# A change to a kernel

A Trainium2 kernel in raw Bass. Each change is traced through the code before it is run; then its result is given, and at the end why.

## The inputs

From the reference program:

~~~python
kernel_name = 'mk_gnn_ffn_d1_gnn_r32_8a2679'
~~~

The reference program's inputs, by name, type and shape:

~~~text
x: float32 [3125, 256]
src: int32 [53125]
dst: int32 [53125]
L0_gnn_W: float32 [256, 256]
L0_ffn_router_w: float32 [8, 256]
L0_ffn_w1: float32 [8, 256, 256]
L0_ffn_b1: float32 [8, 256]
L0_ffn_w2: float32 [8, 256, 256]
L0_ffn_b2: float32 [8, 256]
~~~

## The kernel

This version passes the check below. Parts that the changes do not touch are left out, as marked.

~~~python
import concourse.bass as bass
from concourse import mybir
from contextlib import ExitStack
F32 = mybir.dt.float32
F16 = mybir.dt.float16
BF16 = mybir.dt.bfloat16
I32 = mybir.dt.int32
U32 = mybir.dt.uint32
ALU = mybir.AluOpType
ACT = mybir.ActivationFunctionType
AXX = mybir.AxisListType.X
P = 128
def gnn_moe(nc, x, src, dst, W, router_w, w1, b1, w2, b2, out):
    N, D = x.shape
    E = src.shape[0]
    NE = router_w.shape[0]
    KD = D // P
    NT = -(-N // P)
    NP = NT * P
    FULL = N // P
    TAIL = N - FULL * P
    GROUP = 16
    GPT = P // GROUP
    NG = NT * GPT
    J = 3
    WIN = J * P
    COLS = GROUP * NT
    BT = 5
    NB = NT // BT
    HG = NG // 2
    EC = 104
    EQ = 4
    NCH = EC * EQ
    EP = NCH * P
    TAB = EP + 4 * P
    PADNODE = NP
    PADVAL = float(PADNODE * NP + PADNODE)
    MAXR = -(-EP // WIN)
    RING = 4
    EPS = 1e-5
    CONSTS = 14
    assert NT % BT == 0 and NB % 2 == 1 and EP >= E and KD == 2 and NT * P == NP
    ctx = ExitStack()
    with ctx:
        def sb(name, shape, dt):
            return ctx.enter_context(nc.sbuf_tensor(name, shape, dt))
        def sem(name):
            return ctx.enter_context(nc.semaphore(name))
        X = sb("X", [P, NT, D], F32)
        identf = sb("identf", [P, P], F32)
        identh = sb("identh", [P, P], F16)
        WT = sb("WT", [P, KD, D], F32)
        rs = sb("rs", [P, NT], F32)
        deg = sb("deg", [P, NT], F32)
        stats = sb("stats", [P, NT, 6], F32)
        mean = sb("mean", [P, NT], F32)
        rstd = sb("rstd", [P, NT], F32)
        lt1 = sb("lt1", [P, NT], F32)
        lt2 = sb("lt2", [P, NT], F32)
        xn = sb("xn", [P, 5, D], F32)
        xT = sb("xT", [P, 5, KD, P], F32)
        Wsb = xT[:, 0:KD, :, :].rearrange("p h k n -> p h (k n)")
        ARENA = 57600
        arena = sb("arena", [P, ARENA], F16)
        lowhot = arena[:, 0:P * NCH].rearrange("p (j c) -> p j c", c=NCH)
        AT = arena[:, 0:2 * NT * BT * P].rearrange("p (s a k c) -> p s a k c", s=2, a=NT, k=BT)
        o = 2 * NT * BT * P
        H = arena[:, o:o + 3 * NT * D].bitcast(BF16).rearrange("p (s t d) -> p s t d", s=3, t=NT)
        o += 3 * NT * D
        CNT = arena[:, o:o + NT * P].rearrange("p (a d) -> p a d", a=NT)
        assert o + NT * P <= ARENA and P * NCH <= ARENA
        x2T = arena[:, 0:2 * KD * NP].bitcast(F32).rearrange("p (k n) -> p k n", k=KD)
# ... lines 73 to 76 left out
        o += 2 * 2 * KD * D
        w2s = arena[:, o:o + 2 * 2 * KD * D].bitcast(F32).rearrange("p (s k n) -> p s k n", s=2, k=KD)
        assert o + 2 * 2 * KD * D <= ARENA
        SECOND = 45600
        second = sb("second", [P, SECOND // 2], F16)
        def lay(base, first, end):
            at = [first]
            def piece(rows, shape, dt):
                n = 1
                for d in shape:
                    n *= d
                size = n * (2 if dt == F16 else 4)
                v = base[0:rows, at[0] // 2:(at[0] + size) // 2]
                at[0] += size
                assert at[0] <= end
                v = v if dt == F16 else v.bitcast(dt)
                if len(shape) == 2:
                    v = v.rearrange("p (a b) -> p a b", b=shape[1])
                if len(shape) == 3:
                    v = v.rearrange("p (a b c) -> p a b c", b=shape[1], c=shape[2])
                return v
            return piece
# ... lines 99 to 112 left out
        keytabf = early(P, [NT, GROUP], F32)
        kcmp = early(1, [MAXR], F32)
        late = lay(second, 0, SECOND)
        hf = late(P, [5, D], F32)
        hself = late(P, [5, D], F32)
        aggs = late(P, [5, D], F32)
        hotlow = late(P, [RING, J, P], F16)
        hotkey = late(P, [RING, J, COLS], F16)
        winI = late(P, [J, NG], I32)
        lowwI = late(P, [J, NG], I32)
        keywI = late(P, [J, NG], I32)
        wrows = late(P, [2, WIN], F32)
        lowk = late(P, [J, NG], F32)
        key = late(P, [J, NG], F32)
        hres = late(P, [D], F32)
        tail = lay(arena, 2 * P * NCH, 2 * ARENA)
        rowm = tail(1, [NCH], F32)
        rowp = tail(1, [NCH], F32)
# ... lines 131 to 161 left out
        roundsI = sb("roundsI", [1, 1], I32)
# ... lines 163 to 165 left out
        iotah = sb("iotah", [P, P], F16)
        ones = sb("ones", [1, P], F32)
        zerosh = sb("zerosh", [P, P], F16)
        rw = sb("rw", [NE, D], F32)
        rwT = sb("rwT", [P, KD, NE], F32)
        b1s = sb("b1s", [NE, D], F32)
        b1T = sb("b1T", [P, KD, NE], F32)
        iota8 = sb("iota8", [P, NT, NE], F32)
        lt3 = sb("lt3", [P, NT], F32)
        done = sb("done", [1, 1], F32)
        bank = [ctx.enter_context(nc.psum_tensor(f"bank{i}", [P, 512], F32)) for i in range(8)]
        edge_table = nc.dram_tensor("edge_table", [TAB, 1], F32, kind="Internal").ap()
# ... lines 178 to 180 left out
        s_w = sem("small_weights_loaded")
# ... lines 182 to 193 left out
        s_rounds = sem("rounds_ready")
# ... lines 195 to 198 left out
        s_rs = sem("degree_scale_ready")
# ... lines 200 to 203 left out
        s_xn = sem("normalised_rows_ready")
        s_tr = sem("row_transposes_in_psum")
        s_xT = sem("row_transposes_copied")
        s_h = sem("features_in_psum")
        s_hc = sem("features_copied")
        s_hsplit = sem("features_split")
        s_p = sem("pool_chain")
        s_idx = sem("window_starts_ready")
        s_wg = sem("windows_gathered")
        s_wt = sem("windows_in_psum")
# ... lines 214 to 220 left out
        s_ac = sem("aggregates_copied")
        s_aa = sem("aggregates_added")
        s_b1e = sem("pair_biases_ready")
        s_window = sem("window_starts_seen")
        s_lg1 = sem("tile_logits_in_psum")
        s_round_end = sem("round_done")
        s_hf = sem("scaled_features_ready")
        s_vr = sem("vector_chain_in_rounds")
        s_stat = sem("tile_statistics_done")
        s_x2 = sem("normalised_rows_kept")
# ... lines 231 to 247 left out
        HR = 5
        CB = 2
        TB = 2
        AR = 5
        TPR = NT * BT
        AGR = NB * NT
        AB = NT // BT
        assert AB == BT == 5 and GPT == 8
        FREE_Y = 2 * BT
        HALFC = BT * P // 2
        AFTER_GROUP = {3: 0, 5: 1, 7: 2}
        AFTER_BATCH = {1: 3, 3: 4}
        EARLIER = [4, 0, 0, 0, 1]
        def half_slot(q):
            return bank[4 + q % 4][:, 0:D]
        def row_slot(q):
            return bank[q][:, 0:D]
        def feat_slot(q):
            return bank[q][:, D:2 * D]
        def blocks(eng, r, step):
            with eng.Fori(0, BT) as k:
                step(r, k, 0, 0, None, None)
            with eng.Fori(0, (NB - 1) // 2) as i:
                for odd in range(2):
                    with eng.Fori(0, BT) as k:
                        step(r, k, i * 2 + (1 + odd), 1 - odd, i * 2 + odd, odd)
            with eng.Fori(0, BT) as k:
                step(r, k, None, None, NB - 1, 0)
        @block.sync
        def _(sp):
            whole = E // (EQ * P)
            rest = E - whole * EQ * P
            sp.wait_ge(s_pad, 3)
            for ten, dram in ((edst, dst), (esrc, src)):
                v = dram[0:whole * EQ * P].rearrange("(p c) -> p c", c=EQ * P)
                sp.dma_start(ten[0:96, :], v[0:96, :]).then_inc(s_edges, 16)
                sp.dma_start(ten[96:whole, :], v[96:whole, :]).then_inc(s_edges, 16)
                sp.dma_start(ten[whole:whole + 1, 0:rest],
                             dram[whole * EQ * P:E].rearrange("(p c) -> p c", p=1)).then_inc(s_edges, 16)
            sp.dma_start(Wsb, W.rearrange("(h p) c -> p h c", p=P)).then_inc(s_w, 16)
            sp.dma_start(rw[:], router_w).then_inc(s_w, 16)
            sp.dma_start(b1s[:], b1).then_inc(s_w, 16)
            for a in range(0, FULL, 6):
                sp.dma_start(X[:, a:a + 6, :],
                             x[a * P:(a + 6) * P, :].rearrange("(t p) c -> p t c", p=P)).then_inc(s_x, 16)
            cut = TAIL // 16 * 16
            sp.dma_start(X[0:cut, FULL, :], x[FULL * P:FULL * P + cut, :]).then_inc(s_x, 16)
            sp.dma_start(X[cut:TAIL, FULL, :], x[FULL * P + cut:N, :]).then_inc(s_x, 16)
            sp.wait_ge(s_val, 1)
            sp.wait_ge(s_const, 1)
            tab = edge_table.rearrange("n o -> (n o)")
            sp.dma_start(tab[0:EP].rearrange("(p c) -> p c", c=EQ * P), eval_[:]).then_inc(s_table, 16)
            sp.dma_start(tab[EP:TAB].rearrange("(p c) -> p c", p=1), padrow[:]).then_inc(s_table, 16)
            def load_expert(e, slot):
                for ten, dram in ((w1s, w1), (w2s, w2)):
                    sp.dma_start(ten[:, slot, :, :], dram[bass.ds(e, 1), :, :].rearrange(
                        "o (k p) c -> p (o k) c", p=P)).then_inc(s_ew[slot], 16)
            sp.wait_ge(s_round_end, 1)
            sp.dma_start(b2s[:], b2).then_inc(s_b2, 16)
            load_expert(0, 0)
            load_expert(1, 1)
            with sp.Fori(1, NE // 2) as i:
                for slot in range(2):
                    sp.wait_ge(s_y, FREE_Y + (i - 1) * (2 * NT) + (slot + 1) * NT)
                    load_expert(i * 2 + slot, slot)
            for t in range(0, FULL, 6):
                sp.wait_ge(s_yd, AR + (NE - 1) * NT + t + 6)
                sp.dma_start(out[t * P:(t + 6) * P, :].rearrange("(t p) c -> p t c", p=P),
                             X[:, t:t + 6, :]).then_inc(s_out, 16)
            sp.wait_ge(s_yd, AR + NE * NT)
            sp.dma_start(out[FULL * P:FULL * P + cut, :], X[0:cut, FULL, :]).then_inc(s_out, 16)
            sp.dma_start(out[FULL * P + cut:N, :], X[cut:TAIL, FULL, :]).then_inc(s_out, 16)
            sp.wait_ge(s_out, 16 * (FULL // 6 + 2))
        @block.gpsimd
        def _(pool):
            pool.memset(edst[96:EC, :], PADNODE).then_inc(s_pad, 1)
            pool.wait_ge(s_pad, 1)
            pool.memset(esrc[96:EC, :], PADNODE).then_inc(s_pad, 1)
            pool.wait_ge(s_pad, 2)
            pool.memset(X[:, FULL, :], 0.0).then_inc(s_pad, 1)
            pool.sem_inc(s_hsplit, HR)
            pool.sem_inc(s_aa, AR)
            pool.sem_inc(s_x2, HR)
            n = [0]
            def const(ins):
                n[0] += 1
                ins.then_inc(s_const, 1)
            def iota(tile, pattern, mult):
                const(pool.iota(tile, pattern=pattern, base=0, channel_multiplier=mult,
                                allow_small_or_imprecise_dtypes=True))
# ... lines 338 to 358 left out
            for h in range(2):
                pool.indirect_dma_start(grow[0:HG, h, :], None, rows,
                                        bass.IndirectOffsetOnAxis(cgI[0:HG, h:h + 1], 0)).then_inc(s_grow, 16)
            with pool.Fori(0, NT // 5) as i:
                for q in range(5):
                    t = i * 5 + q
                    pool.wait_ge(s_hc, t + 1 + HR)
                    pool.wait_ge(s_hsplit, t + HR)
                    pool.tensor_tensor(hres[:], hf[:, q, :], H[:, 0, bass.ds(t, 1), :].rearrange("p o d -> p (o d)"),
                                       ALU.subtract).then_inc(s_p, 1)
                    pool.wait_ge(s_p, t * 3 + 1)
                    pool.tensor_copy(H[:, 1, bass.ds(t, 1), :].rearrange("p o d -> p (o d)"), hres[:]).then_inc(s_p, 1)
                    xt = X[:, bass.ds(t, 1), :].rearrange("p o d -> p (o d)")
                    pool.tensor_tensor(xt, xt, hself[:, q, :], ALU.add).then_inc(s_p, 1)
                    pool.wait_ge(s_p, t * 3 + 3)
                    pool.tensor_tensor(H[:, 2, bass.ds(t, 1), :].rearrange("p o d -> p (o d)"), hres[:],
                                       H[:, 1, bass.ds(t, 1), :].rearrange("p o d -> p (o d)"),
                                       ALU.subtract).then_inc(s_hsplit, 1)
            pool.wait_ge(s_rounds, 1)
            R = pool.value_load(roundsI[0:1, 0:1], min_val=1, max_val=MAXR)
            with pool.Fori(0, R) as r:
                pool.wait_ge(s_idx, r + 1)
                pool.sem_inc(s_window, 1)
                for h in range(2):
                    pool.indirect_dma_start(wrows[0:HG, h, :], None, edge_table,
                                            bass.IndirectOffsetOnAxis(startI[0:HG, h:h + 1], 0)).then_inc(s_wg, 16)
                with pool.Fori(0, NB) as b:
                    with pool.Fori(0, BT) as k:
                        for q in range(BT):
                            pool.wait_ge(s_ac, r * AGR + b * NT + k * BT + (q + AR + 1))
                            xt = X[:, bass.ds(k * BT + q, 1), :].rearrange("p o d -> p (o d)")
                            pool.tensor_tensor(xt, xt, aggs[:, q, :], ALU.add).then_inc(s_aa, 1)
            pool.memset(done[:], 0.0).then_inc(s_round_end, 1)
            with pool.Fori(0, NT // 5) as i:
                for q in range(5):
                    t = i * 5 + q
                    pool.wait_ge(s_xT, NT + t + 1)
                    pool.tensor_copy(x2T[:, :, bass.ds(t * P, P)], xT[:, q, :, :])
                    xt = X[:, bass.ds(t, 1), :].rearrange("p o d -> p (o d)")
                    pool.tensor_tensor(xt, xt, xn[:, q, :], ALU.add).then_inc(s_x2, 1)
        @block.scalar
        def _(act):
            act.sem_inc(s_cc, CB)
            act.sem_inc(s_tc, TB)
            act.sem_inc(s_ac, AR)
            act.sem_inc(s_hc, HR)
            act.sem_inc(s_gelu, 4)
            act.wait_ge(s_wT, 1)
            act.activation(WT[:], bank[5][:, :].rearrange("p (k n) -> p k n", k=KD), ACT.Copy).then_inc(s_wTc, 1)
            act.activation(rwT[:], bank[6][:, 0:KD * NE].rearrange("p (k n) -> p k n", k=KD), ACT.Copy).then_inc(s_wTc, 1)
            act.activation(b1T[:], bank[6][:, 64:64 + KD * NE].rearrange("p (k n) -> p k n", k=KD),
                           ACT.Copy).then_inc(s_wTc, 1)
            act.wait_ge(s_var, 1)
            act.activation(lt2[:], lt1[:], ACT.Sqrt).then_inc(s_std, 1)
            act.wait_ge(s_deg, 1)
            act.activation(deg[:], bank[7][:, 0:NT], ACT.Sqrt, bias=1.0).then_inc(s_sqrt, 1)
            act.wait_ge(s_rs, 1)
            with act.Fori(0, NT // 5) as i:
                for q in range(5):
                    t = i * 5 + q
                    act.wait_ge(s_tr, t + 1 + HR)
                    act.activation(xT[:, q, :, :], row_slot(q).rearrange("p (k n) -> p k n", k=KD),
                                   ACT.Copy).then_inc(s_xT, 1)
                    act.wait_ge(s_rs, 1)
                    act.wait_ge(s_h, t + 1)
                    act.wait_ge(s_hsplit, t + 1)
                    scale = rs[:, bass.ds(t, 1)]
                    act.activation(hf[:, q, :], feat_slot(q), ACT.Copy, scale=scale).then_inc(s_hf, 1)
                    act.activation(H[:, 0, bass.ds(t, 1), :].rearrange("p o d -> p (o d)"), feat_slot(q),
                                   ACT.Copy, scale=scale)
                    act.wait_ge(s_rs, 1)
                    act.wait_ge(s_hf, t + 1)
                    act.activation(hself[:, q, :], hf[:, q, :], ACT.Copy, scale=scale).then_inc(s_hc, 1)
            def step(r, k, bb, slot, ab, aslot):
                def aggregate(q):
                    n = r * AGR + ab * NT + k * BT + (q + 1)
                    act.wait_ge(s_rs, 1)
                    act.wait_ge(s_ag, n)
                    act.wait_ge(s_aa, n)
                    act.activation(aggs[:, q, :], half_slot(q), ACT.Copy,
                                   scale=rs[:, bass.ds(k * BT + q, 1)]).then_inc(s_ac, 1)
                if bb is None:
                    for q in range(BT):
                        aggregate(q)
                    return
                for g in range(GPT):
                    n = r * NG + bb * (BT * GPT) + k * GPT + (g + 1)
                    act.wait_ge(s_cnt, n + RING)
                    act.activation(CNT[:, :, g * GROUP:(g + 1) * GROUP],
                                   bank[g % CB][:, 0:COLS].rearrange("p (a d) -> p a d", a=NT),
                                   ACT.Copy).then_inc(s_cc, 1)
                    if ab is not None and g in AFTER_GROUP:
                        aggregate(AFTER_GROUP[g])
                for b in range(BT):
                    n = r * TPR + bb * (BT * BT) + k * BT + (b + 1)
                    act.wait_ge(s_deg, 1)
                    act.wait_ge(s_tp, n)
                    act.activation(AT[:, slot, b * AB:(b + 1) * AB, bass.ds(k, 1), :].rearrange("p a o c -> p a (o c)"),
                                   bank[2 + b % TB][:, :].bitcast(F16)[:, 0:AB * P].rearrange("p (a c) -> p a c", a=AB),
                                   ACT.Copy).then_inc(s_tc, 1)
                    if ab is not None and b in AFTER_BATCH:
                        aggregate(AFTER_BATCH[b])
            act.wait_ge(s_rounds, 1)
            R = act.value_load(roundsI[0:1, 0:1], min_val=1, max_val=MAXR)
# ... lines 463 to 490 left out
        @block.vector
        def _(dve):
            dve.sem_inc(s_yd, AR)
            count = [0]
            def link(ins):
                count[0] += 1
                ins.then_inc(s_v, 1)
                dve.wait_ge(s_v, count[0])
# ... lines 499 to 504 left out
            L = EQ * P - 1
# ... lines 506 to 514 left out
            for h in range(2):
                link(dve.tensor_scalar(cmpb[0:HG, :], bank[1][0:HG, 0:NCH], thr[0:HG, h:h + 1], None, ALU.is_lt))
                link(dve.tensor_reduce(cg[0:HG, h:h + 1], cmpb[0:HG, :], AXX, ALU.add))
            dve.tensor_copy(cgI[0:HG, :], cg[0:HG, :]).then_inc(s_cg, 1)
            dve.wait_ge(s_srcT, 1)
            link(dve.tensor_copy(srcI[:], bank[2][:, 0:NCH]))
            dve.tensor_scalar(lowI[:], srcI[:], P - 1, None, ALU.bitwise_and)
            link(dve.tensor_scalar(highI[:], srcI[:], 7, None, ALU.arith_shift_right))
            dve.tensor_copy(lowh[:], lowI[:])
            link(dve.tensor_copy(highh[:], highI[:]))
            with dve.Fori(0, NT // 5) as i:
                for u in range(5):
                    j = i * 5 + u
                    dve.tensor_scalar(highhot[:, bass.ds(j, 1), :].rearrange("p o c -> p (o c)"), highh[:],
                                      iotaf[:, bass.ds(j, 1)], None, ALU.is_equal).then_inc(s_hots, 1)
            with dve.Fori(0, P // 8) as i:
                for u in range(8):
                    j = i * 8 + u
                    dve.tensor_scalar(lowhot[:, bass.ds(j, 1), :].rearrange("p o c -> p (o c)"), lowh[:],
                                      iotaf[:, bass.ds(j, 1)], None, ALU.is_equal).then_inc(s_hots, 1)
            dve.wait_ge(s_grow, 32)
            for h in range(2):
                link(dve.tensor_tensor_scan(gscan[0:HG, h, :], grow[0:HG, h, :], grow[0:HG, h, :], 0.0, ALU.max, ALU.max))
                link(dve.tensor_scalar(cmpb[0:HG, 0:P], gscan[0:HG, h, :], thr[0:HG, h:h + 1], None, ALU.is_lt))
                link(dve.tensor_reduce(ng[0:HG, h:h + 1], cmpb[0:HG, 0:P], AXX, ALU.add))
            dve.scalar_tensor_tensor(start[0:HG, :], cg[0:HG, :], float(P), ng[0:HG, :], ALU.mult, ALU.add).then_inc(s_start, 1)
            dve.wait_ge(s_start, 1)
            link(dve.tensor_copy(startc[0:HG, :], start[0:HG, :]))
            dve.wait_ge(s_strow, 1)
            link(dve.tensor_copy(bound[:], bank[0][0:1, 0:NG + 3 * EC]))
            link(dve.tensor_tensor(diff[:, 0:NG - 1], bound[:, 1:NG], bound[:, 0:NG - 1], ALU.subtract))
            dve.tensor_reduce(small[:, 0:1], diff[:, 0:NG - 1], AXX, ALU.max)
# ... lines 547 to 556 left out
            def layernorm(base):
                with dve.Fori(0, NT // 5) as i:
                    for u in range(5):
                        t = i * 5 + u
                        dve.bn_stats(stats[:, bass.ds(t, 1), :].rearrange("p o s -> p (o s)"),
                                     X[:, bass.ds(t, 1), :].rearrange("p o d -> p (o d)")).then_inc(s_stat, 1)
                dve.wait_ge(s_stat, base * NT + NT)
                me, mo, ve, vo = (stats[:, :, c] for c in (1, 4, 2, 5))
                dve.tensor_tensor(lt1[:], me, mo, ALU.add)
                link(dve.tensor_tensor(lt2[:], me, mo, ALU.subtract))
                dve.tensor_scalar(mean[:], lt1[:], 0.5, None, ALU.mult)
                dve.tensor_tensor(rstd[:], ve, vo, ALU.add)
                link(dve.scalar_tensor_tensor(lt3[:], lt2[:], 0.25, lt2[:], ALU.mult, ALU.mult))
                link(dve.scalar_tensor_tensor(lt2[:], rstd[:], 1.0 / D, lt3[:], ALU.mult, ALU.add))
                dve.tensor_scalar(lt1[:], lt2[:], EPS, None, ALU.add).then_inc(s_var, 1)
                dve.wait_ge(s_std, base + 1)
                link(dve.reciprocal(rstd[:], lt2[:]))
            def normalise(base):
                with dve.Fori(0, NT // 5) as i:
                    for q in range(5):
                        t = i * 5 + q
                        dve.wait_ge(s_tr, base * NT + t + 1)
                        if base:
                            dve.wait_ge(s_x2, t + 1)
                        dve.tensor_scalar(xn[:, q, :], X[:, bass.ds(t, 1), :].rearrange("p o d -> p (o d)"),
                                          mean[:, bass.ds(t, 1)], rstd[:, bass.ds(t, 1)],
                                          ALU.subtract, ALU.mult).then_inc(s_xn, 1)
            dve.wait_ge(s_x, 16 * (FULL // 6 + 2))
            layernorm(0)
            dve.wait_ge(s_sqrt, 1)
            dve.reciprocal(rs[:], deg[:]).then_inc(s_rs, 1)
            normalise(0)
            R = dve.value_load(roundsI[0:1, 0:1], min_val=1, max_val=MAXR)
            KR = 3
            with dve.Fori(0, R) as r:
                def rlink(ins, n):
                    ins.then_inc(s_vr, 1)
                    dve.wait_ge(s_vr, r * KR + n)
                dve.tensor_copy(startI[0:HG, :], startc[0:HG, :]).then_inc(s_idx, 1)
                dve.wait_ge(s_idx, r + 1)
                rlink(dve.tensor_scalar(startc[0:HG, :], startc[0:HG, :], float(WIN), float(EP), ALU.add, ALU.min), 1)
                dve.wait_ge(s_wt, r + 1)
                dve.tensor_copy(winI[:, 0:2, :], bank[2][:, 0:2 * NG].rearrange("p (j g) -> p j g", j=2))
                rlink(dve.tensor_copy(winI[:, 2:3, :], bank[3][:, 0:NG].rearrange("p (j g) -> p j g", j=1)), 2)
                dve.tensor_scalar(lowwI[:], winI[:], P - 1, None, ALU.bitwise_and)
                rlink(dve.tensor_scalar(keywI[:], winI[:], 7, None, ALU.arith_shift_right), 3)
                dve.tensor_copy(lowk[:], lowwI[:])
                dve.tensor_tensor(key[:], keywI[:], gbase[:], ALU.subtract).then_inc(s_key, 1)
                dve.wait_ge(s_sqrt, 1)
                dve.wait_ge(s_key, r + 1)
# ... lines 607 to 615 left out
                        last.then_inc(s_hot, 1)
            dve.wait_ge(s_round_end, 1)
            layernorm(1)
            normalise(1)
            dve.wait_ge(s_lg, 1)
            link(dve.tensor_copy(logits[:], bank[7][:, 0:NT * NE].rearrange("p (t e) -> p t e", t=NT)))
            link(dve.tensor_reduce(rowr[:], logits[:], AXX, ALU.max))
            wide8 = lambda a: a.unsqueeze(2).to_broadcast([P, NT, NE])
            dve.tensor_tensor(logits[:], logits[:], wide8(rowr[:]), ALU.subtract).then_inc(s_ex, 1)
            dve.wait_ge(s_exd, 1)
            link(dve.tensor_reduce(rowr[:], probs[:], AXX, ALU.add))
# ... lines 627 to 663 left out
        def _(pe):
# ... lines 665 to 683 left out
                pe.transpose(bank[6][:, k * NE:(k + 1) * NE], rw[:, k * P:(k + 1) * P], identf[0:NE, 0:NE])
                last = pe.transpose(bank[6][:, 64 + k * NE:64 + (k + 1) * NE], b1s[:, k * P:(k + 1) * P], identf[0:NE, 0:NE])
            last.then_inc(s_wT, 1)
            pe.wait_ge(s_start, 1)
            for h in range(2):
                mm(bank[0][0:1, h * HG:(h + 1) * HG], start[0:HG, h:h + 1], identf[0:HG, 0:HG], start=True, stop=True)
            for n, col in enumerate((fdst[:, EQ * P - 1:EQ * P], fdst[:, 0:1], unsorted[:])):
# ... lines 691 to 694 left out
            for c in range(NCH):
                mm(bank[7][:, 0:NT], lowhot[:, :, c], highhot[:, :, c], start=False, stop=False)
            mm(bank[7][:, 0:NT], zerosh[:], zerosh[:, 0:NT], start=False, stop=True).then_inc(s_deg, 1)
            def transpose_rows(base, i, q):
                pe.wait_ge(s_xn, base * NT + i * 5 + (q + 1))
                for k in range(KD):
                    last = pe.transpose(row_slot(q)[:, k * P:(k + 1) * P], xn[:, q, k * P:(k + 1) * P], identf[:])
                last.then_inc(s_tr, 1)
            def features(i, q):
                pe.wait_ge(s_xT, i * 5 + (q + 1))
                pe.wait_ge(s_hc, i * 5 + (q + 1))
                for k in range(KD):
                    last = mm(feat_slot(q), xT[:, q, k, :], WT[:, k, :], start=(k == 0), stop=(k == KD - 1))
                last.then_inc(s_h, 1)
            pe.wait_ge(s_wTc, 3)
            pe.wait_ge(s_rounds, 1)
            with pe.Fori(0, NT // 5) as i:
                transpose_rows(0, i, 0)
                for q in range(1, 5):
                    transpose_rows(0, i, q)
                    features(i, q - 1)
                features(i, 4)
            def step(r, k, bb, slot, ab, aslot):
                def aggregate(q):
                    n = r * AGR + ab * NT + k * BT + (q + 1)
                    pe.wait_ge(s_ac, n + EARLIER[q])
                    for j in range(BT):
                        for s in range(3):
                            last = mm(half_slot(q),
                                      AT[:, aslot, bass.ds(k * BT + q, 1), j, :].rearrange("p o c -> p (o c)"),
                                      H[:, s, bass.ds(ab * BT + j, 1), :].rearrange("p o d -> p (o d)"),
                                      start=(j == 0 and s == 0), stop=(j == BT - 1 and s == 2))
                    last.then_inc(s_ag, 1)
                if ab is not None:
                    pe.wait_ge(s_tc, r * TPR + ab * NT + (NT + TB))
                if bb is None:
                    for q in range(BT):
                        aggregate(q)
                    return
                for g in range(GPT):
                    n = r * NG + bb * (BT * GPT) + k * GPT + (g + 1)
                    pe.wait_ge(s_hot, n)
                    pe.wait_ge(s_cc, n)
                    for j in range(J):
                        last = mm(bank[g % CB][:, 0:COLS], hotlow[:, g % RING, j, :], hotkey[:, g % RING, j, :],
                                  start=(j == 0), stop=(j == J - 1))
                    last.then_inc(s_cnt, 1)
                    if ab is not None and g in AFTER_GROUP:
                        aggregate(AFTER_GROUP[g])
                pe.wait_ge(s_cc, r * NG + bb * (BT * GPT) + k * GPT + (GPT + CB))
                for b in range(BT):
                    n = r * TPR + bb * NT + k * BT + (b + 1)
                    pe.wait_ge(s_tc, n + (1 if b == 0 else 0))
                    for u in range(AB):
                        last = pe.transpose(bank[2 + b % TB][:, :].bitcast(F16)[:, u * P:(u + 1) * P],
                                            CNT[:, b * AB + u, :], identh[:])
                    last.then_inc(s_tp, 1)
                    if ab is not None and b in AFTER_BATCH:
                        aggregate(AFTER_BATCH[b])
            pe.wait_ge(s_hsplit, NT + HR)
            R = pe.value_load(roundsI[0:1, 0:1], min_val=1, max_val=MAXR)
            with pe.Fori(0, R) as r:
                pe.wait_ge(s_wg, r * 32 + 32)
                pe.wait_ge(s_tc, r * TPR + TB)
                for j in range(J):
# ... lines 760 to 765 left out
            def route(i, q):
                pe.wait_ge(s_xT, NT + i * 5 + (q + 1))
                for k in range(KD):
                    last = mm(bank[7][:, bass.ds(i * (5 * NE) + q * NE, NE)], xT[:, q, k, :], rwT[:, k, :],
                              start=(k == 0), stop=(k == KD - 1))
                last.then_inc(s_lg1, 1)
# ... lines 772 to 817 left out
_INS = ["x", "src", "dst", "L0_gnn_W", "L0_ffn_router_w", "L0_ffn_w1", "L0_ffn_b1", "L0_ffn_w2", "L0_ffn_b2"]
def kernel(**inputs):
# ... lines 820 to 825 left out
    for name in _INS:
        a = _np.ascontiguousarray(inputs[name])
        arrays[f"in_{name}"] = a
        args.append(nc.dram_tensor(f"in_{name}", a.shape, _mybir.dt.from_np(a.dtype), kind="ExternalInput").ap())
    shape = inputs["x"].shape
    args.append(nc.dram_tensor("out", shape, _mybir.dt.float32, kind="ExternalOutput").ap())
# ... lines 832 to 835 left out
~~~

## The check

Each version is built for the chip and then run in the instruction-level simulator with its race detector on. The run must end, and the outputs must be finite and agree with the reference within bounds. A version can fail by a data race, a semaphore race, a deadlock, NaN or inf, wrong values, a read of memory that it has not written, or a refusal by the build. The simulator fills memory that was never written with NaN and refuses most reads of bytes that still belong to an earlier tile. The race detector takes semaphore waits and drains, with what follows from them, as order. Queue order serves between TensorE's matmuls and transposes, except in the row-tile case below; on another engine it does not order a compute instruction's write after an earlier compute instruction's read, whatever the distance. It also counts as data races, when nothing orders them, two engines on one PSUM bank and 32-partition quadrant, reads included; two matmuls from different row tiles of one tiling mode into one bank and quadrant; and two Pool instructions in which different Q7 cores both read or both write the same 16 partitions, the cores being counted from each operand's start partition. A wait on an engine's compute instruction covers its earlier compute instructions. Most reads of SBUF or PSUM bytes last written under another tensor's name are refused, padding included.

## Change 1, to the kernel above

~~~diff
--- before.py
+++ after.py
@@ -51,6 +51,14 @@
         identh = sb("identh", [P, P], F16)
         WT = sb("WT", [P, KD, D], F32)
         rs = sb("rs", [P, NT], F32)
+        rs2 = sb("rs2", [P, NT], F32)
+        rsup = sb("rsup", [P, NT], F32)
+        rsdown = sb("rsdown", [P, NT], F32)
+        wmax = sb("wmax", [P, 2], F32)
+        scaleb = sb("scaleb", [P, 2], F32)
+        wtop = sb("wtop", [1, 4], F32)
+        wexp = sb("wexp", [1, 1], I32)
+        wpow = sb("wpow", [1, 2], I32)
         deg = sb("deg", [P, NT], F32)
         stats = sb("stats", [P, NT, 6], F32)
         mean = sb("mean", [P, NT], F32)
@@ -60,13 +68,15 @@
         xn = sb("xn", [P, 5, D], F32)
         xT = sb("xT", [P, 5, KD, P], F32)
         Wsb = xT[:, 0:KD, :, :].rearrange("p h k n -> p h (k n)")
+        rw = xT[0:NE, KD, :, :].rearrange("p k n -> p (k n)")
+        b1s = xT[0:NE, KD + 1, :, :].rearrange("p k n -> p (k n)")
         ARENA = 57600
         arena = sb("arena", [P, ARENA], F16)
         lowhot = arena[:, 0:P * NCH].rearrange("p (j c) -> p j c", c=NCH)
         AT = arena[:, 0:2 * NT * BT * P].rearrange("p (s a k c) -> p s a k c", s=2, a=NT, k=BT)
         o = 2 * NT * BT * P
-        H = arena[:, o:o + 3 * NT * D].bitcast(BF16).rearrange("p (s t d) -> p s t d", s=3, t=NT)
-        o += 3 * NT * D
+        H = arena[:, o:o + 2 * NT * D].rearrange("p (s t d) -> p s t d", s=2, t=NT)
+        o += 2 * NT * D
         CNT = arena[:, o:o + NT * P].rearrange("p (a d) -> p a d", a=NT)
         assert o + NT * P <= ARENA and P * NCH <= ARENA
         x2T = arena[:, 0:2 * KD * NP].bitcast(F32).rearrange("p (k n) -> p k n", k=KD)
@@ -77,7 +87,8 @@
         o += 2 * 2 * KD * D
         w2s = arena[:, o:o + 2 * 2 * KD * D].bitcast(F32).rearrange("p (s k n) -> p s k n", s=2, k=KD)
         assert o + 2 * 2 * KD * D <= ARENA
-        SECOND = 45600
+        wrows = sb("wrows", [P, 2, WIN], F32)
+        SECOND = 43600
         second = sb("second", [P, SECOND // 2], F16)
         def lay(base, first, end):
             at = [first]
@@ -113,7 +124,6 @@
         keytabf = early(P, [NT, GROUP], F32)
         kcmp = early(1, [MAXR], F32)
         late = lay(second, 0, SECOND)
-        hf = late(P, [5, D], F32)
         hself = late(P, [5, D], F32)
         aggs = late(P, [5, D], F32)
         hotlow = late(P, [RING, J, P], F16)
@@ -121,10 +131,8 @@
         winI = late(P, [J, NG], I32)
         lowwI = late(P, [J, NG], I32)
         keywI = late(P, [J, NG], I32)
-        wrows = late(P, [2, WIN], F32)
         lowk = late(P, [J, NG], F32)
         key = late(P, [J, NG], F32)
-        hres = late(P, [D], F32)
         tail = lay(arena, 2 * P * NCH, 2 * ARENA)
         rowm = tail(1, [NCH], F32)
         rowp = tail(1, [NCH], F32)
@@ -166,9 +174,7 @@
         iotah = sb("iotah", [P, P], F16)
         ones = sb("ones", [1, P], F32)
         zerosh = sb("zerosh", [P, P], F16)
-        rw = sb("rw", [NE, D], F32)
         rwT = sb("rwT", [P, KD, NE], F32)
-        b1s = sb("b1s", [NE, D], F32)
         b1T = sb("b1T", [P, KD, NE], F32)
         iota8 = sb("iota8", [P, NT, NE], F32)
         lt3 = sb("lt3", [P, NT], F32)
@@ -205,8 +211,13 @@
         s_tr = sem("row_transposes_in_psum")
         s_xT = sem("row_transposes_copied")
         s_h = sem("features_in_psum")
-        s_hc = sem("features_copied")
-        s_hsplit = sem("features_split")
+        s_hc = sem("features_split")
+        s_hself = sem("self_loop_terms_copied")
+        s_hadd = sem("self_loop_terms_added")
+        s_wmax = sem("largest_weights_ready")
+        s_wrow = sem("largest_weights_in_psum")
+        s_ws = sem("feature_range_scale_ready")
+        s_wb = sem("feature_range_scale_spread")
         s_p = sem("pool_chain")
         s_idx = sem("window_starts_ready")
         s_wg = sem("windows_gathered")
@@ -224,7 +235,7 @@
         s_window = sem("window_starts_seen")
         s_lg1 = sem("tile_logits_in_psum")
         s_round_end = sem("round_done")
-        s_hf = sem("scaled_features_ready")
+        s_hi = sem("first_feature_parts_ready")
         s_vr = sem("vector_chain_in_rounds")
         s_stat = sem("tile_statistics_done")
         s_x2 = sem("normalised_rows_kept")
@@ -258,12 +269,26 @@
         AFTER_GROUP = {3: 0, 5: 1, 7: 2}
         AFTER_BATCH = {1: 3, 3: 4}
         EARLIER = [4, 0, 0, 0, 1]
+        EXPO = float(127 + 15 + 126 - (D.bit_length() - 1))
         def half_slot(q):
             return bank[4 + q % 4][:, 0:D]
         def row_slot(q):
             return bank[q][:, 0:D]
         def feat_slot(q):
             return bank[q][:, D:2 * D]
+        def feature_loop(eng, rows, features):
+            AHEAD = 2
+            for q in range(AHEAD):
+                rows(0, q)
+            with eng.Fori(0, NT // 5 - 1) as i:
+                for q in range(5):
+                    n = q + AHEAD
+                    rows(i + n // 5 if n >= 5 else i, n % 5)
+                    features(i, q)
+            for q in range(5):
+                if q + AHEAD < 5:
+                    rows(NT // 5 - 1, q + AHEAD)
+                features(NT // 5 - 1, q)
         def blocks(eng, r, step):
             with eng.Fori(0, BT) as k:
                 step(r, k, 0, 0, None, None)
@@ -285,8 +310,8 @@
                 sp.dma_start(ten[whole:whole + 1, 0:rest],
                              dram[whole * EQ * P:E].rearrange("(p c) -> p c", p=1)).then_inc(s_edges, 16)
             sp.dma_start(Wsb, W.rearrange("(h p) c -> p h c", p=P)).then_inc(s_w, 16)
-            sp.dma_start(rw[:], router_w).then_inc(s_w, 16)
-            sp.dma_start(b1s[:], b1).then_inc(s_w, 16)
+            sp.dma_start(rw, router_w).then_inc(s_w, 16)
+            sp.dma_start(b1s, b1).then_inc(s_w, 16)
             for a in range(0, FULL, 6):
                 sp.dma_start(X[:, a:a + 6, :],
                              x[a * P:(a + 6) * P, :].rearrange("(t p) c -> p t c", p=P)).then_inc(s_x, 16)
@@ -325,7 +350,7 @@
             pool.memset(esrc[96:EC, :], PADNODE).then_inc(s_pad, 1)
             pool.wait_ge(s_pad, 2)
             pool.memset(X[:, FULL, :], 0.0).then_inc(s_pad, 1)
-            pool.sem_inc(s_hsplit, HR)
+            pool.sem_inc(s_hadd, HR)
             pool.sem_inc(s_aa, AR)
             pool.sem_inc(s_x2, HR)
             n = [0]
@@ -359,35 +384,32 @@
             for h in range(2):
                 pool.indirect_dma_start(grow[0:HG, h, :], None, rows,
                                         bass.IndirectOffsetOnAxis(cgI[0:HG, h:h + 1], 0)).then_inc(s_grow, 16)
-            with pool.Fori(0, NT // 5) as i:
-                for q in range(5):
-                    t = i * 5 + q
-                    pool.wait_ge(s_hc, t + 1 + HR)
-                    pool.wait_ge(s_hsplit, t + HR)
-                    pool.tensor_tensor(hres[:], hf[:, q, :], H[:, 0, bass.ds(t, 1), :].rearrange("p o d -> p (o d)"),
-                                       ALU.subtract).then_inc(s_p, 1)
-                    pool.wait_ge(s_p, t * 3 + 1)
-                    pool.tensor_copy(H[:, 1, bass.ds(t, 1), :].rearrange("p o d -> p (o d)"), hres[:]).then_inc(s_p, 1)
-                    xt = X[:, bass.ds(t, 1), :].rearrange("p o d -> p (o d)")
-                    pool.tensor_tensor(xt, xt, hself[:, q, :], ALU.add).then_inc(s_p, 1)
-                    pool.wait_ge(s_p, t * 3 + 3)
-                    pool.tensor_tensor(H[:, 2, bass.ds(t, 1), :].rearrange("p o d -> p (o d)"), hres[:],
-                                       H[:, 1, bass.ds(t, 1), :].rearrange("p o d -> p (o d)"),
-                                       ALU.subtract).then_inc(s_hsplit, 1)
-            pool.wait_ge(s_rounds, 1)
-            R = pool.value_load(roundsI[0:1, 0:1], min_val=1, max_val=MAXR)
-            with pool.Fori(0, R) as r:
-                pool.wait_ge(s_idx, r + 1)
-                pool.sem_inc(s_window, 1)
+            def gather_windows():
                 for h in range(2):
                     pool.indirect_dma_start(wrows[0:HG, h, :], None, edge_table,
                                             bass.IndirectOffsetOnAxis(startI[0:HG, h:h + 1], 0)).then_inc(s_wg, 16)
+            pool.wait_ge(s_idx, 1)
+            gather_windows()
+            with pool.Fori(0, NT // 5) as i:
+                for q in range(5):
+                    t = i * 5 + q
+                    pool.wait_ge(s_hself, t + 1 + HR)
+                    xt = X[:, bass.ds(t, 1), :].rearrange("p o d -> p (o d)")
+                    pool.tensor_tensor(xt, xt, hself[:, q, :], ALU.add).then_inc(s_hadd, 1)
+            R = pool.value_load(roundsI[0:1, 0:1], min_val=1, max_val=MAXR)
+            with pool.Fori(0, R) as r:
+                pool.wait_ge(s_idx, r + 2)
+                pool.wait_ge(s_wt, r + 1)
+                pool.sem_inc(s_window, 1)
+                gather_windows()
                 with pool.Fori(0, NB) as b:
                     with pool.Fori(0, BT) as k:
                         for q in range(BT):
                             pool.wait_ge(s_ac, r * AGR + b * NT + k * BT + (q + AR + 1))
                             xt = X[:, bass.ds(k * BT + q, 1), :].rearrange("p o d -> p (o d)")
                             pool.tensor_tensor(xt, xt, aggs[:, q, :], ALU.add).then_inc(s_aa, 1)
+            pool.wait_ge(s_wg, R * 32 + 32)
+            pool.sem_inc(s_window, 1)
             pool.memset(done[:], 0.0).then_inc(s_round_end, 1)
             with pool.Fori(0, NT // 5) as i:
                 for q in range(5):
@@ -401,8 +423,8 @@
             act.sem_inc(s_cc, CB)
             act.sem_inc(s_tc, TB)
             act.sem_inc(s_ac, AR)
-            act.sem_inc(s_hc, HR)
             act.sem_inc(s_gelu, 4)
+            act.sem_inc(s_hself, HR)
             act.wait_ge(s_wT, 1)
             act.activation(WT[:], bank[5][:, :].rearrange("p (k n) -> p k n", k=KD), ACT.Copy).then_inc(s_wTc, 1)
             act.activation(rwT[:], bank[6][:, 0:KD * NE].rearrange("p (k n) -> p k n", k=KD), ACT.Copy).then_inc(s_wTc, 1)
@@ -412,23 +434,21 @@
             act.activation(lt2[:], lt1[:], ACT.Sqrt).then_inc(s_std, 1)
             act.wait_ge(s_deg, 1)
             act.activation(deg[:], bank[7][:, 0:NT], ACT.Sqrt, bias=1.0).then_inc(s_sqrt, 1)
+            def copy_rows(i, q):
+                act.wait_ge(s_tr, i * 5 + (q + 1 + HR))
+                act.activation(xT[:, q, :, :], row_slot(q).rearrange("p (k n) -> p k n", k=KD),
+                               ACT.Copy).then_inc(s_xT, 1)
+            def copy_features(i, q):
+                t = i * 5 + q
+                act.wait_ge(s_rs, 1)
+                act.wait_ge(s_h, t + 1)
+                act.activation(H[:, 0, bass.ds(t, 1), :].rearrange("p o d -> p (o d)"), feat_slot(q),
+                               ACT.Copy, scale=rsup[:, bass.ds(t, 1)]).then_inc(s_hi, 1)
+                act.wait_ge(s_rs, 1)
+                act.wait_ge(s_hadd, t + 1)
+                act.activation(hself[:, q, :], feat_slot(q), ACT.Copy, scale=rs2[:, bass.ds(t, 1)]).then_inc(s_hself, 1)
             act.wait_ge(s_rs, 1)
-            with act.Fori(0, NT // 5) as i:
-                for q in range(5):
-                    t = i * 5 + q
-                    act.wait_ge(s_tr, t + 1 + HR)
-                    act.activation(xT[:, q, :, :], row_slot(q).rearrange("p (k n) -> p k n", k=KD),
-                                   ACT.Copy).then_inc(s_xT, 1)
-                    act.wait_ge(s_rs, 1)
-                    act.wait_ge(s_h, t + 1)
-                    act.wait_ge(s_hsplit, t + 1)
-                    scale = rs[:, bass.ds(t, 1)]
-                    act.activation(hf[:, q, :], feat_slot(q), ACT.Copy, scale=scale).then_inc(s_hf, 1)
-                    act.activation(H[:, 0, bass.ds(t, 1), :].rearrange("p o d -> p (o d)"), feat_slot(q),
-                                   ACT.Copy, scale=scale)
-                    act.wait_ge(s_rs, 1)
-                    act.wait_ge(s_hf, t + 1)
-                    act.activation(hself[:, q, :], hf[:, q, :], ACT.Copy, scale=scale).then_inc(s_hc, 1)
+            feature_loop(act, copy_rows, copy_features)
             def step(r, k, bb, slot, ab, aslot):
                 def aggregate(q):
                     n = r * AGR + ab * NT + k * BT + (q + 1)
@@ -436,7 +456,7 @@
                     act.wait_ge(s_ag, n)
                     act.wait_ge(s_aa, n)
                     act.activation(aggs[:, q, :], half_slot(q), ACT.Copy,
-                                   scale=rs[:, bass.ds(k * BT + q, 1)]).then_inc(s_ac, 1)
+                                   scale=rsdown[:, bass.ds(k * BT + q, 1)]).then_inc(s_ac, 1)
                 if bb is None:
                     for q in range(BT):
                         aggregate(q)
@@ -491,6 +511,7 @@
         @block.vector
         def _(dve):
             dve.sem_inc(s_yd, AR)
+            dve.sem_inc(s_hc, HR)
             count = [0]
             def link(ins):
                 count[0] += 1
@@ -516,6 +537,9 @@
                 link(dve.tensor_scalar(cmpb[0:HG, :], bank[1][0:HG, 0:NCH], thr[0:HG, h:h + 1], None, ALU.is_lt))
                 link(dve.tensor_reduce(cg[0:HG, h:h + 1], cmpb[0:HG, :], AXX, ALU.add))
             dve.tensor_copy(cgI[0:HG, :], cg[0:HG, :]).then_inc(s_cg, 1)
+            dve.wait_ge(s_w, 48)
+            dve.tensor_reduce(wmax[:, 0:1], Wsb.rearrange("p h c -> p (h c)"), AXX, ALU.max).then_inc(s_wmax, 1)
+            dve.tensor_reduce(wmax[:, 1:2], Wsb.rearrange("p h c -> p (h c)"), AXX, ALU.min).then_inc(s_wmax, 1)
             dve.wait_ge(s_srcT, 1)
             link(dve.tensor_copy(srcI[:], bank[2][:, 0:NCH]))
             dve.tensor_scalar(lowI[:], srcI[:], P - 1, None, ALU.bitwise_and)
@@ -527,11 +551,24 @@
                     j = i * 5 + u
                     dve.tensor_scalar(highhot[:, bass.ds(j, 1), :].rearrange("p o c -> p (o c)"), highh[:],
                                       iotaf[:, bass.ds(j, 1)], None, ALU.is_equal).then_inc(s_hots, 1)
+            dve.wait_ge(s_wrow, 1)
+            dve.tensor_reduce(wtop[:, 0:1], bank[3][0:1, 0:P], AXX, ALU.max)
+            link(dve.tensor_reduce(wtop[:, 1:2], bank[3][0:1, P:2 * P], AXX, ALU.min))
+            link(dve.tensor_scalar(wtop[:, 1:2], wtop[:, 1:2], -1.0, None, ALU.mult))
+            link(dve.tensor_tensor(wtop[:, 0:1], wtop[:, 0:1], wtop[:, 1:2], ALU.max))
+            link(dve.tensor_scalar(wexp[:], wtop[:, 0:1].bitcast(I32), 23, None, ALU.arith_shift_right))
+            link(dve.tensor_copy(wtop[:, 1:2], wexp[:]))
+            link(dve.tensor_scalar(wtop[:, 2:3], wtop[:, 1:2], -1.0, EXPO, ALU.mult, ALU.add))
+            link(dve.tensor_scalar(wtop[:, 2:3], wtop[:, 2:3], 253.0, float(1 << 23), ALU.min, ALU.mult))
+            link(dve.tensor_scalar(wtop[:, 3:4], wtop[:, 2:3], -1.0, 254.0 * (1 << 23), ALU.mult, ALU.add))
+            dve.tensor_copy(wpow[:], wtop[:, 2:4]).then_inc(s_ws, 1)
             with dve.Fori(0, P // 8) as i:
                 for u in range(8):
                     j = i * 8 + u
                     dve.tensor_scalar(lowhot[:, bass.ds(j, 1), :].rearrange("p o c -> p (o c)"), lowh[:],
                                       iotaf[:, bass.ds(j, 1)], None, ALU.is_equal).then_inc(s_hots, 1)
+            dve.wait_ge(s_wb, 1)
+            link(dve.tensor_copy(scaleb[:], bank[4][:, 0:2]))
             dve.wait_ge(s_grow, 32)
             for h in range(2):
                 link(dve.tensor_tensor_scan(gscan[0:HG, h, :], grow[0:HG, h, :], grow[0:HG, h, :], 0.0, ALU.max, ALU.max))
@@ -540,6 +577,7 @@
             dve.scalar_tensor_tensor(start[0:HG, :], cg[0:HG, :], float(P), ng[0:HG, :], ALU.mult, ALU.add).then_inc(s_start, 1)
             dve.wait_ge(s_start, 1)
             link(dve.tensor_copy(startc[0:HG, :], start[0:HG, :]))
+            dve.tensor_copy(startI[0:HG, :], startc[0:HG, :]).then_inc(s_idx, 1)
             dve.wait_ge(s_strow, 1)
             link(dve.tensor_copy(bound[:], bank[0][0:1, 0:NG + 3 * EC]))
             link(dve.tensor_tensor(diff[:, 0:NG - 1], bound[:, 1:NG], bound[:, 0:NG - 1], ALU.subtract))
@@ -571,30 +609,45 @@
                 dve.tensor_scalar(lt1[:], lt2[:], EPS, None, ALU.add).then_inc(s_var, 1)
                 dve.wait_ge(s_std, base + 1)
                 link(dve.reciprocal(rstd[:], lt2[:]))
-            def normalise(base):
-                with dve.Fori(0, NT // 5) as i:
-                    for q in range(5):
-                        t = i * 5 + q
-                        dve.wait_ge(s_tr, base * NT + t + 1)
-                        if base:
-                            dve.wait_ge(s_x2, t + 1)
-                        dve.tensor_scalar(xn[:, q, :], X[:, bass.ds(t, 1), :].rearrange("p o d -> p (o d)"),
-                                          mean[:, bass.ds(t, 1)], rstd[:, bass.ds(t, 1)],
-                                          ALU.subtract, ALU.mult).then_inc(s_xn, 1)
+            def normalise(base, i, q):
+                t = i * 5 + q
+                dve.wait_ge(s_tr, base * NT + t + 1)
+                if base:
+                    dve.wait_ge(s_x2, t + 1)
+                xt = X[:, bass.ds(t, 1), :].rearrange("p o d -> p (o d)")
+                dve.tensor_scalar(xn[:, q, :], xt, mean[:, bass.ds(t, 1)], rstd[:, bass.ds(t, 1)],
+                                  ALU.subtract, ALU.mult).then_inc(s_xn, 1)
+            def split_features(i, q):
+                t = i * 5 + q
+                dve.wait_ge(s_hi, t + 1)
+                part = H[:, :, bass.ds(t, 1), :].rearrange("p s o d -> p s (o d)")
+                dve.scalar_tensor_tensor(part[:, 1, :], feat_slot(q), rsup[:, bass.ds(t, 1)], part[:, 0, :],
+                                         ALU.mult, ALU.subtract).then_inc(s_hc, 1)
             dve.wait_ge(s_x, 16 * (FULL // 6 + 2))
             layernorm(0)
             dve.wait_ge(s_sqrt, 1)
-            dve.reciprocal(rs[:], deg[:]).then_inc(s_rs, 1)
-            normalise(0)
+            link(dve.reciprocal(rs[:], deg[:]))
+            dve.tensor_tensor(rs2[:], rs[:], rs[:], ALU.mult)
+            dve.tensor_scalar(rsdown[:], rs[:], scaleb[:, 1:2], None, ALU.mult)
+            dve.tensor_scalar(rsup[:], rs[:], scaleb[:, 0:1], None, ALU.mult).then_inc(s_rs, 1)
+            dve.wait_ge(s_rs, 1)
+            for q in range(5):
+                normalise(0, 0, q)
+            with dve.Fori(0, NT // 5 - 1) as i:
+                for q in range(5):
+                    split_features(i, q)
+                    normalise(0, i + 1, q)
+            for q in range(5):
+                split_features(NT // 5 - 1, q)
             R = dve.value_load(roundsI[0:1, 0:1], min_val=1, max_val=MAXR)
             KR = 3
             with dve.Fori(0, R) as r:
                 def rlink(ins, n):
                     ins.then_inc(s_vr, 1)
                     dve.wait_ge(s_vr, r * KR + n)
+                rlink(dve.tensor_scalar(startc[0:HG, :], startc[0:HG, :], float(WIN), float(EP), ALU.add, ALU.min), 1)
+                dve.wait_ge(s_wg, r * 32 + 32)
                 dve.tensor_copy(startI[0:HG, :], startc[0:HG, :]).then_inc(s_idx, 1)
-                dve.wait_ge(s_idx, r + 1)
-                rlink(dve.tensor_scalar(startc[0:HG, :], startc[0:HG, :], float(WIN), float(EP), ALU.add, ALU.min), 1)
                 dve.wait_ge(s_wt, r + 1)
                 dve.tensor_copy(winI[:, 0:2, :], bank[2][:, 0:2 * NG].rearrange("p (j g) -> p j g", j=2))
                 rlink(dve.tensor_copy(winI[:, 2:3, :], bank[3][:, 0:NG].rearrange("p (j g) -> p j g", j=1)), 2)
@@ -616,7 +669,9 @@
                         last.then_inc(s_hot, 1)
             dve.wait_ge(s_round_end, 1)
             layernorm(1)
-            normalise(1)
+            with dve.Fori(0, NT // 5) as i:
+                for q in range(5):
+                    normalise(1, i, q)
             dve.wait_ge(s_lg, 1)
             link(dve.tensor_copy(logits[:], bank[7][:, 0:NT * NE].rearrange("p (t e) -> p t e", t=NT)))
             link(dve.tensor_reduce(rowr[:], logits[:], AXX, ALU.max))
@@ -684,6 +739,12 @@
                 pe.transpose(bank[6][:, k * NE:(k + 1) * NE], rw[:, k * P:(k + 1) * P], identf[0:NE, 0:NE])
                 last = pe.transpose(bank[6][:, 64 + k * NE:64 + (k + 1) * NE], b1s[:, k * P:(k + 1) * P], identf[0:NE, 0:NE])
             last.then_inc(s_wT, 1)
+            pe.wait_ge(s_wmax, 2)
+            for m in range(2):
+                last = mm(bank[3][0:1, m * P:(m + 1) * P], wmax[:, m:m + 1], identf[:], start=True, stop=True)
+            last.then_inc(s_wrow, 1)
+            pe.wait_ge(s_ws, 1)
+            mm(bank[4][:, 0:2], ones[:], wpow[:].bitcast(F32), start=True, stop=True).then_inc(s_wb, 1)
             pe.wait_ge(s_start, 1)
             for h in range(2):
                 mm(bank[0][0:1, h * HG:(h + 1) * HG], start[0:HG, h:h + 1], identf[0:HG, 0:HG], start=True, stop=True)
@@ -700,30 +761,29 @@
                 for k in range(KD):
                     last = pe.transpose(row_slot(q)[:, k * P:(k + 1) * P], xn[:, q, k * P:(k + 1) * P], identf[:])
                 last.then_inc(s_tr, 1)
+            def rows(i, q):
+                pe.wait_ge(s_hc, i * 5 + (q + 1))
+                pe.wait_ge(s_hself, i * 5 + (q + 1))
+                transpose_rows(0, i, q)
             def features(i, q):
                 pe.wait_ge(s_xT, i * 5 + (q + 1))
-                pe.wait_ge(s_hc, i * 5 + (q + 1))
                 for k in range(KD):
                     last = mm(feat_slot(q), xT[:, q, k, :], WT[:, k, :], start=(k == 0), stop=(k == KD - 1))
                 last.then_inc(s_h, 1)
             pe.wait_ge(s_wTc, 3)
             pe.wait_ge(s_rounds, 1)
-            with pe.Fori(0, NT // 5) as i:
-                transpose_rows(0, i, 0)
-                for q in range(1, 5):
-                    transpose_rows(0, i, q)
-                    features(i, q - 1)
-                features(i, 4)
+            pe.wait_ge(s_wb, 1)
+            feature_loop(pe, rows, features)
             def step(r, k, bb, slot, ab, aslot):
                 def aggregate(q):
                     n = r * AGR + ab * NT + k * BT + (q + 1)
                     pe.wait_ge(s_ac, n + EARLIER[q])
                     for j in range(BT):
-                        for s in range(3):
+                        for s in range(2):
                             last = mm(half_slot(q),
                                       AT[:, aslot, bass.ds(k * BT + q, 1), j, :].rearrange("p o c -> p (o c)"),
                                       H[:, s, bass.ds(ab * BT + j, 1), :].rearrange("p o d -> p (o d)"),
-                                      start=(j == 0 and s == 0), stop=(j == BT - 1 and s == 2))
+                                      start=(j == 0 and s == 0), stop=(j == BT - 1 and s == 1))
                     last.then_inc(s_ag, 1)
                 if ab is not None:
                     pe.wait_ge(s_tc, r * TPR + ab * NT + (NT + TB))
@@ -751,7 +811,7 @@
                     last.then_inc(s_tp, 1)
                     if ab is not None and b in AFTER_BATCH:
                         aggregate(AFTER_BATCH[b])
-            pe.wait_ge(s_hsplit, NT + HR)
+            pe.wait_ge(s_hc, NT + HR)
             R = pe.value_load(roundsI[0:1, 0:1], min_val=1, max_val=MAXR)
             with pe.Fori(0, R) as r:
                 pe.wait_ge(s_wg, r * 32 + 32)
~~~

### Trace

1. Hunks in order.
- New SBUF tensors `rs2`, `rsup`, `rsdown`, `wmax`, `scaleb`, `wtop`, `wexp`, `wpow`.
- `rw`, `b1s` become views of `xT` slots 2 and 3; `H` becomes two F16 parts, so `CNT` moves down.
- `wrows` gets its own tensor; `SECOND` 45600 to 43600; `hf`, `hres` leave `late`.
- Semaphores: `s_hsplit`, `s_hf` go; `s_hself`, `s_hadd`, `s_wmax`, `s_wrow`, `s_ws`, `s_wb`, `s_hi` come.
- `EXPO`; `feature_loop` runs rows two tiles ahead of features.
- SP: `rw`, `b1s` loads land in `xT`.
- Pool: seeds `s_hadd`; gathers windows one round ahead; the split is removed.
- ACT: seeds `s_hself`; `copy_rows`, `copy_features` read `bank[q]`; aggregates use `rsdown`.
- DVE: seeds `s_hc`; reduces `Wsb`; reads `bank[3]`, `bank[4]`; early `startI`; `split_features` reads `feat_slot(q)`; round head reordered.
- PE: matmuls into `bank[3]`, `bank[4]`; `rows` waits; two parts in `aggregate`; final wait on `s_hc`.

2. Sizes. `assert AB == BT == 5` with `AB = NT // BT` gives NT = 25; `bank[5][:, :]` holds KD*D = 512 columns, so D = 256; NG = 200, HG = 100, COLS = 400, WIN = 384.
`late` in bytes: `hself` 5120, `aggs` 5120, `hotlow` 4*3*128*2 = 3072, `hotkey` 4*3*400*2 = 9600, five [3, 200] four-byte pieces 12000; total 34912, under 43600. The `early` pieces are left out, so their fit in 43600 is not shown.
Arena: `AT` 32000, `H` 12800, `CNT` 3200, total 48000 of 57600.
SBUF growth per partition: +3072 (`wrows`), about +350 (small tensors), -2000, -2048 (`rw`, `b1s`); the net is slightly negative.

3. `rw`, `b1s` inside `xT`. Does ACT overwrite slots 2 and 3 before PE transposes them? `copy_rows` follows `act.wait_ge(s_wT, 1)`, and `s_wT` rides on the last transpose of `b1s`. That wait closes it. The bytes are written and read under the name `xT`.
DVE's reads of `Wsb` (slots 0, 1) follow `dve.wait_ge(s_w, 48)`, the full count of three DMAs. ACT's later write follows `act.wait_ge(s_rs, 1)`, which covers DVE's earlier instructions. Ordered.

4. Scale chain. PE waits `s_wmax` 2, writes `bank[3][0:1, ...]`, raises `s_wrow`. Both matmuls use `start=True` in one bank; the second clears bits, not data, and nothing accumulates. DVE reads after `s_wrow`; each dependent step is a `link`, and the link on the second reduce covers the first. PE waits `s_ws` 1, writes `bank[4][:, 0:2]`; DVE copies after `s_wb`. Later PE writes to banks 3 and 4 follow `s_xn`, raised after those reads.
Cycle? PE blocks on `s_ws` before `s_start`; DVE raises `s_ws` after needing `s_srcT`, whose producer lies in the left-out PE lines, so that order is not shown.
Values: EXPO = 127+15+126-8 = 260; `wtop[2]` is (260 - e)*2^23, an integer with few significant bits, exact in fp32 and below 2^31 by the cap 253. `wtop[3]` has exponent 254 - (260 - e), the inverse power. `rsup * rsdown` equals `rs * rs`, as before. Since the sum of |xn| is at most 256 and |W| < 2^(e-126), scaled features stay under 2^15, inside F16.

5. Feature loop on PE and ACT: order rows0, rows1, rows2, f0, rows3, f1, rows4, f2, rows5, f3, and so on to f24. At i = 0, q = 3: n = 5, `rows(1, 0)`, tile 5. `rows` waits `s_hc` 6 and `s_hself` 6; both are seeded with 5, so split 0 and the `hself` copy of tile 0 must be done before bank 0 is rewritten. At tile 24 the waits are 25, meaning tile 19, the same bank 4. PE against both readers across trips is closed.
`features(t)` waits `s_xT` t+1, so PE writes `feat_slot` after ACT's read of `row_slot` in that bank.
DVE order: n0..n4, split0, n5, split1. split0 needs `s_hi` 1, reached after copy_rows 0..2 and f0; n5 waits `s_tr` 6 (the seed of 5 is implied by ACT's unchanged `t + 1 + HR`). rows5 needs n5, split0 and hself0, none of which needs rows5. No cycle appears.

6. Who reads `feat_slot(0)`, that is `bank[0][:, 256:512]`, after f0? ACT issues two reads:
`act.activation(H[:, 0, ...], feat_slot(q), ...).then_inc(s_hi, 1)`, then after `act.wait_ge(s_hadd, t + 1)`,
`act.activation(hself[:, q, :], feat_slot(q), ...).then_inc(s_hself, 1)`.
DVE does `dve.wait_ge(s_hi, t + 1)` and then `scalar_tensor_tensor(part[:, 1, :], feat_slot(q), ...)`.
Is DVE's read ordered with ACT's second read? `s_hi` = 1 covers the first activation and earlier ones only. DVE's earlier waits (`s_rs` 1, `s_tr` up to 5) say nothing of `hself`. In the other direction, ACT waits on `s_rs` 1, `s_h` 1 and `s_hadd` 1; the last is met by the seed `pool.sem_inc(s_hadd, HR)`, and none follows from `s_hc`. `split_features` holds no wait on `s_hself`, and `copy_features` none on `s_hc`.
So at t = 0 both engines are released by the completion or issue of the same activation and read bank 0 on all 128 partitions. The Trainium skill, "PSUM — Partial Sum Buffer", states that two engines on one bank and quadrant collide even when both only read, and the check counts this as a data race. The passing version had ACT alone reading this bank. For t = 12 (`s_hadd` 13, Pool's add of tile 7) and t = 24 (add of tile 19) the wait leads back to hself and n of earlier tiles, never to split t. The conflict stands on every tile.

7. Operand legality of the split: one PSUM tensor input, one SBUF F16 input, an SBUF pointer scalar, all from partition 0, F16 output to SBUF. This fits the limit of one PSUM input.

8. Pool's `X += hself`. Does it follow DVE's read of `X` tile t? `s_hself` t+6 follows `s_h`, `s_xT`, `s_tr`, `s_xn` of tile t. ACT's rewrite of `hself` slot q waits `s_hadd` t+1, the add of tile t-5. Both hold. The first aggregate add to `X` waits `s_ac` and follows PE's `s_hc` 30; its order against the last `hself` adds on Pool is not given by a printed wait, a possible later fault.

9. Windows. First gather: `s_idx` 1, `s_wg` to 32; `wrows` now has its own bytes. Round 0: DVE advances `startc`, waits `s_wg` 32, writes `startI`, `s_idx` 2; Pool waits `s_idx` 2 and `s_wt` 1, then gathers to 64. PE waits 32, and the second gather cannot start before `s_wt` 1, so the count is unambiguous. The last gather is awaited at `R * 32 + 32`. Starts are capped at EP, with 512 pad rows against WIN = 384. Pool's dropped `s_rounds` wait: `value_load` follows `s_hself` 30, which follows PE's `pe.wait_ge(s_rounds, 1)`. In round r+1 the write of `startc` follows the read for `startI` through later self-waits on `s_vr`. No wait on `s_window` is printed.

10. Weighing. Space and legality show no printed refusal. The faults left open in steps 4, 8 and 9 rest on unseen lines or come later. The ACT and DVE reads of one PSUM bank in step 6 are unordered on every schedule, starting at tile 0 of the feature loop. The version should fail there as a PSUM bank conflict.

Verdict before the run: it fails with a data race (chance of passing: 4 in 100).

### Result

The version failed with a data race.

~~~text
PsumBankConflict: PSUM bank conflict (core 0): DVE READ(bank0) and the earlier Activation READ(bank0) both use PSUM bank 0, partitions 0-31, and nothing orders them: the earlier instruction is Activation instruction #10 and engine DVE is only synchronized with Activation instructions through #9.
Prior Instruction I-505 : ACT Activation out=[dt.float32@second_set:[[10900, 128], [1, 256]]] in=[dt.float32@bank0_set+256:[[512, 128], [1, 256]], 0, dt.float32@rs2_set:R[Activation_tmp_503][[25, 128], [1, 1]], 0] func=ActivationFunctionType.Copy  update:S[self_loop_terms_copied]++1
Current Instruction I-1928 : DVE TensorScalarPtr out=[dt.float16@arena_set:R[DVE_tmp_1926][[57600, 128], [1, 256]]] in=[dt.float32@bank0_set+256:[[512, 128], [1, 256]], dt.float32@rsup_set:R[DVE_tmp_1931][[25, 128], [1, 1]], dt.float16@arena_set:R[DVE_tmp_1937][[57600, 128], [1, 256]]] op0=AluOpType.mult reverse0=False op1=AluOpType.subtract reverse1=False apply_transpose=False is_tensor_scalar_addr=False is_scalar_tensor_tensor=True is_tensor_tensor_scan=False negate_second_output=False  update:S[features_split]++1
~~~

## Trying a fix

Step 6 found this: I-1928, the `split_features` read, and I-505, Activation #10, the `hself` read, meet on bank 0; DVE's `s_hi` wait reaches only #9. DVE must wait for `s_hself`. Placed there, `s_hc` also covers ACT's last reads before PE reuses the banks.

~~~diff
--- before.py
+++ after.py
@@ -621,4 +621,5 @@
                 t = i * 5 + q
                 dve.wait_ge(s_hi, t + 1)
+                dve.wait_ge(s_hself, t + 1 + HR)
                 part = H[:, :, bass.ds(t, 1), :].rearrange("p s o d -> p s (o d)")
                 dve.scalar_tensor_tensor(part[:, 1, :], feat_slot(q), rsup[:, bass.ds(t, 1)], part[:, 0, :],
~~~

`s_hself` is seeded with 5, so `t + 1 + HR` means that ACT's second read of tile t is complete; PE rewrites the bank only after `s_hc`. The `hself` copy waits for Pool's add of tile t-5, never for split t, so no cycle arises. Pool's adds of tiles 20 to 24 precede its aggregate adds, which the `s_aa` chain covers. The remaining risk is a fault hidden in the rounds, where no `s_window` waiter is printed and `early` pieces are unprinted. Chance of passing: 80 in 100.

The patched version passed the check.

The pass confirms that waiting for the `hself` copy closes the fault in the simulator; the patched version was not run on a chip. It is a cure: the two reads become serial. The try's "DVE must wait for `s_hself`" is too strict: the bank needs an order between the two reads, and a wait of ScalarE's second read on `s_hc` for the same tile would give one too (not run). The `s_hi` wait is now redundant. The forecast calls the "`early` pieces" unprinted, but `keytabf = early(P, [NT, GROUP], F32)` and `kcmp` are printed; its doubt about `s_window` rested on left-out lines.

## Why change 1 failed

The Trainium skill, "PSUM — Partial Sum Buffer", gives the rule: two engines may not be in one bank and quadrant at once. Before the change only ScalarE read `feat_slot`; Pool split the features from `hf` in SBUF. On a chip harm is likely too: the page reports status 1004 and mostly wrong data for overlapping readers, and ScalarE's second read likely starts just as VectorE is released (not run).

The trace in hindsight. Step 6 decided it, with the right pair and tile.

Its "ACT alone reading this bank" is too wide: VectorE copies `bound` from `bank[0]` earlier. That copy takes 512 columns of partition 0; what held was that ScalarE alone read the features put in `feat_slot`.

Step 8's "a possible later fault" is wrong. No printed wait orders the first aggregate add directly after the last `hself` adds, but those write other tiles. The first one writes tile 0, whose `hself` add is covered by ScalarE's `s_hadd` waits, as are those of tiles 1 to 19. For tiles 20 to 24, `act.wait_ge(s_aa, n)` in the first block with n = 21 to 25 waits on later Pool instructions, which covers the `hself` adds, and Pool then waits on `s_ac`.

The fit of `early` (step 2), `s_srcT` (step 4), the seed of `s_tr` (step 5) and `s_window` (step 9) rested on left-out lines. The patched version keeps them and passes, which settles them for the build and the simulator only. Step 2's "The `early` pieces are left out" is too wide, as in the forecast: two of them are printed.

To carry over. When a change lets a second engine read or write a PSUM bank, list every access of the first engine to the same bank and quadrant, and check that each is ordered with the new access, by a wait on either engine. A wait on the instruction that produces the needed data is not enough when another read of the bank follows it and nothing else orders that read.
